# A change to a kernel

A Trainium2 kernel in raw Bass. Each change is traced through the code before it is run; then its result is given, and at the end why.

## The inputs

From the reference program:

~~~python
kernel_name = 'mk_prb_d2_jaxref_r8_c2f5c0'
~~~

The reference program's inputs, by name, type and shape:

~~~text
L0_attn_x: float32 [4, 512, 256]
L0_attn_wq: float32 [256, 256]
L0_attn_bq: float32 [256]
L0_attn_wk: float32 [256, 256]
L0_attn_bk: float32 [256]
L0_attn_wv: float32 [256, 256]
L0_attn_bv: float32 [256]
L0_attn_wo: float32 [256, 256]
L0_attn_bo: float32 [256]
L0_ffn_router_weight: float32 [32, 256]
L0_ffn_e_bias: float32 [32]
L0_ffn_Wg: float32 [32, 176, 256]
L0_ffn_Wu: float32 [32, 176, 256]
L0_ffn_Wd: float32 [32, 256, 176]
L0_ffn_sWg: float32 [352, 256]
L0_ffn_sWu: float32 [352, 256]
L0_ffn_sWd: float32 [256, 352]
L1_attn_Wq: float32 [16, 256]
L1_attn_Wk: float32 [16, 256]
L1_attn_Wog: float32 [256, 256]
L1_attn_Wig: float32 [256, 256]
L1_attn_g_weight: float32 [256]
L1_ffn_gate_weight: float32 [8, 256]
L1_ffn_gate_w: float32 [8, 176, 256]
L1_ffn_up_w: float32 [8, 176, 256]
L1_ffn_down_w: float32 [8, 256, 176]
L1_ffn_sh_gate_w: float32 [352, 256]
L1_ffn_sh_up_w: float32 [352, 256]
L1_ffn_sh_down_w: float32 [256, 352]
~~~

## The kernel

This version passes the check below. Parts that the changes do not touch are left out, as marked.

~~~python
from contextlib import ExitStack
import numpy as np
import concourse.bass as bass
from concourse import mybir
F32 = mybir.dt.float32
F32R = mybir.dt.float32r
ALU = mybir.AluOpType
ACT = mybir.ActivationFunctionType
AX_X = mybir.AxisListType.X
P = 128
D = 256
KD = D // P
BATCH, SEQ = 4, 512
T = BATCH * SEQ
BLK = 512
NBLK = T // BLK
NT = T // P
HEAD = 16
LN_EPS = 1e-5
E0, G0, F0 = 32, 8, 176
TOPG0, TOPK0, SCALE0 = 4, 8, 2.5
E1, G1, F1 = 8, 4, 176
TOPG1, TOPK1 = 2, 2
# ... lines 24 to 30 left out
C_ID, C_HEADS, C_CAUSAL, C_START, C_TRI = 0, P, 2 * P, 3 * P, 3 * P + SEQ
C_ALL = C_TRI + G0 * G0 + G1 * G1 + E1 * E1 + 2
C_EPS, C_TINY = C_ALL - 2, C_ALL - 1
C_HSEL = C_ALL
# ... lines 35 to 43 stand in the diff
class Phase:
    def __init__(self, layer, half, first):
        self.layer, self.half, self.first = layer, half, first
# ... lines 47 to 51 left out
        self.last = first + self.tiles
# ... lines 53 to 59 left out
def build(nc, x_t, x_nat, w_attn, vecs, rows, consts, w_gla, moe0, moe1, expand0, expand1, out_t):
    with ExitStack() as ctx:
        def sb(name, shape, dt=F32):
            return ctx.enter_context(nc.sbuf_tensor(name, shape, dt))
        def sem(name):
            return ctx.enter_context(nc.semaphore(name))
        banks = ctx.enter_context(nc.psum_tensor("banks", [P, 8, BLK], F32))
        bank = [banks[:, i, :] for i in range(8)]
        x = sb("x", [P, KD, T])
        xn = sb("xn", [P, KD, T])
        xn_hi = sb("xn_hi", [P, KD, T], F32R)
# ... lines 71 to 84 stand in the diff
        wo_hi = sb("wo_hi", [P, KD, D], F32R)
        wo_lo = sb("wo_lo", [P, KD, D], F32R)
# ... lines 87 to 94 left out
        gate = sb("gate", [P, 2, BLK])
# ... lines 96 to 105 stand in the diff
        top = sb("top", [P, NT, 8])
        tot = sb("tot", [P, NT, 1])
        comb = sb("comb", [P, NT, KC0])
        comb_t = sb("comb_t", [KC0, T], F32R)
        with ExitStack() as own0:
            def sb0(name, shape, dt=F32):
                return own0.enter_context(nc.sbuf_tensor(name, shape, dt))
            w0_raw = sb0("w0_raw", [P, KD, 4 * D])
# ... lines 114 to 130 stand in the diff
        og_hi = sb("og_hi", [P, KD, 2 * D], F32R)
# ... lines 132 to 143 left out
        def f(ap):
            return ap.bitcast(F32)
        x_in = [sem(f"x_in{c}") for c in range(NBLK)]
        const_in = sem("const_in")
        small_in = sem("small_in")
# ... lines 149 to 155 left out
        norm_tp = sem("norm_tp")
        normed = sem("normed")
        norm_hi = sem("norm_hi")
        norm_lo = sem("norm_lo")
        small_hi_done = sem("small_hi_done")
        small_lo_done = sem("small_lo_done")
        logits_done = sem("logits_done")
        score_done = sem("score_done")
# ... lines 164 to 167 left out
        kv_biased = sem("kv_biased")
        kv_min = sem("kv_min")
        kv_exped = sem("kv_exped")
        kv_full = sem("kv_full")
        kv_hi_done = sem("kv_hi_done")
# ... lines 173 to 180 stand in the diff
        state_mm = sem("state_mm")
        state_masked = sem("state_masked")
        state_hi_done = sem("state_hi_done")
        state_lo_done = sem("state_lo_done")
        ratio_mm = sem("ratio_mm")
        attn_nat = sem("attn_nat")
        attn_tp = sem("attn_tp")
        state_clear = sem("state_clear")
        attn_done = sem("attn_done")
# ... lines 190 to 207 left out
        gla_act = sem("gla_act")
# ... lines 209 to 234 left out
        def blk(c):
            return slice(c * BLK, (c + 1) * BLK)
# ... lines 237 to 253 stand in the diff
                sp.dma_start(w_raw[:, n % 2, :], src[m]).then_inc(raw_in[n % 2], 16)
                sp.dma_start(e_raw[0:ph.kc, n % 2, :], sel[m]).then_inc(raw_in[n % 2], 16)
            for ph in PHASES:
                if ph.layer == 1 and ph.half == 0:
                    sp.wait_ge(attn_done, BATCH)
# ... lines 259 to 288 left out
        def _(pool):
            nc.gpsimd.memset(mean_w[:], 1.0 / D)
            nc.gpsimd.memset(ones[:], 1.0)
            nc.gpsimd.memset(state[:], 0.0).then_inc(const_made, 1)
# ... lines 293 to 321 stand in the diff
            last.then_inc(pool_chain, 1)
            pool.wait_ge(small_in, 32)
# ... lines 324 to 354 left out
        def _(pe):
            def three(out, w, wsl, m, msl, start, stop):
                (wh, wl), (mh, ml) = w, m
                pe.matmul(out, wh[wsl], mh[msl], start=start, stop=False, skip_group_check=True)
                pe.matmul(out, wh[wsl], ml[msl], start=False, stop=False, skip_group_check=True)
                return pe.matmul(out, wl[wsl], mh[msl], start=False, stop=stop, skip_group_check=True)
            XN = (xn_hi, xn_lo)
# ... lines 362 to 372 left out
            def to_width(layer, c):
                q = NBLK * layer + c
                pe.wait_ge(nat_normed, q + 1)
                if c >= 2:
                    pe.wait_ge(normed, q - 1)
# ... lines 378 to 391 stand in the diff
                pe.wait_ge(comb_done, layer + 1)
                for c in range(NBLK):
                    if c >= 2:
                        pe.wait_ge(comb_t_done, NBLK * layer + c - 1)
                    for j in range(4):
                        mm = pe.transpose(bank[c % 2][0:kc, j * P:(j + 1) * P],
                                          comb[:, 4 * c + j, 0:kc], cst[:, C_ID:C_ID + P])
                    mm.then_inc(comb_tp, 1)
# ... lines 400 to 406 stand in the diff
                    pe.wait_ge(kv_biased, t - 1)
                for k in range(KD):
                    mm = three(bank[t % 2][:], XN, (everything, k, slice(t * P, t * P + P)),
                               W0, (everything, k, slice(D, 3 * D)), k == 0, k == 1)
                mm.then_inc(kv_mm, 1)
# ... lines 412 to 418 stand in the diff
                    for k in range(KD):
                        mm = three(bank[2 + m][:], W0, (everything, k, slice(m * P, m * P + P)),
                                   XN, (everything, k, blk(b)), k == 0, k == 1)
                    mm.then_inc(q_mm, 1)
            def state_product(t):
                b, j, r = t // 4, t % 4, t % KV_RING
                pe.wait_ge(kv_lo_done, t + 1)
                if t == 0:
                    pe.wait_ge(normed, NBLK)
                if j == 0 and b >= 1:
                    pe.wait_ge(state_masked, 2 * b)
                for hb in range(2):
# ... lines 431 to 448 stand in the diff
                for k in range(KD):
                    for j in range(4):
                        mm = pe.transpose(bank[2 + k][:, j * P:(j + 1) * P], a_nat[:, j // 2, j % 2, k * P:(k + 1) * P],
# ... lines 452 to 478 stand in the diff
                pe.wait_ge(gu_lo_done, tile + 1)
# ... lines 480 to 503 left out
            def experts(ph, begin):
# ... lines 505 to 515 left out
                for u in range(2 * (t0 + 2 * ph.pairs), 2 * ph.last):
                    if u + 1 < 2 * ph.last:
                        unit_front(ph, 0, (u + 1) // 2, u + 1)
# ... lines 519 to 524 stand in the diff
                            if half == 1:
# ... lines 526 to 546 left out
            for c in range(NBLK):
# ... lines 548 to 565 stand in the diff
                    pe.wait_ge(v_done, i)
                for k in range(KD):
                    mm = pe.transpose(bank[0][:, k * P:(k + 1) * P],
# ... lines 569 to 604 left out
            def mean_square(c):
                pe.wait_ge(osq_done, c + 1)
                if c >= 1:
# ... lines 608 to 615 stand in the diff
                if u >= 4:
                    pe.wait_ge(go_silu, u - 3)
                for k in range(KD):
                    three(to[:], OG, (everything, k, slice(D + m * P, D + m * P + P)),
                          XN, (everything, k, blk(c)), k == 0, False)
                pe.wait_ge(o_lo_done, c + 1)
                for k in range(KD):
# ... lines 623 to 628 stand in the diff
                pe.wait_ge(diag_done, c + 1)
                if c >= 1:
# ... lines 631 to 639 stand in the diff
            experts(PHASES[2], begin1(0))
            experts(PHASES[3], begin1(1))
        @block.scalar
        def _(act):
# ... lines 644 to 654 left out
            def norm(layer):
                norm_std(layer, 0)
                norm_std(layer, 1)
                for c in range(NBLK):
                    norm_parts(layer, c)
                    if c + 2 < NBLK:
# ... lines 661 to 672 stand in the diff
                    act.wait_ge(state_mm, t - KV_RING + 1)
                nc.scalar.copy(kv_hi[:, t % KV_RING, 0:2 * D], kv[:, t % KV_RING, :]).then_inc(kv_hi_done, 1)
            def state_h(u):
                act.wait_ge(state_masked, u + 1)
                if u >= 2:
                    act.wait_ge(ratio_mm, u // 2 * 2)
                nc.scalar.copy(state_hi[:, u % 2, :], state[:, u % 2, :]).then_inc(state_hi_done, 1)
            def attn_evac(b):
                act.wait_ge(attn_tp, b + 1)
# ... lines 682 to 731 stand in the diff
                if needed(4 * i + 2 * tb - 2):
                    act.wait_ge(up_mm, 4 * i + (2 * tb - 2))
                nc.scalar.copy(e_sel[0:ph.kc, par, :], e_raw[0:ph.kc, par, :]).then_inc(gu_hi_done, 1)
                nc.scalar.copy(w_gu_hi[:, par, :], w_raw[:, par, 0:2 * D]).then_inc(gu_hi_done, 1)
# ... lines 736 to 777 left out
            nc.scalar.activation(rec_q[:], bank[0][:], ACT.Silu).then_inc(gla_act, 1)
            act.wait_ge(gla_kq_mm, 2)
# ... lines 780 to 787 stand in the diff
                    act.wait_ge(o_mm, i - 1)
                nc.scalar.copy(v_nat[:, i % 2, :], bank[0][:, 0:D]).then_inc(v_done, 1)
# ... lines 790 to 800 left out
            for i in range(NCH):
# ... lines 802 to 807 stand in the diff
                if c >= 2:
                    act.wait_ge(ms_mm, c - 1)
                nc.scalar.activation(square[:, c % 2], xn[:, :, blk(c)], ACT.Square).then_inc(osq_done, 1)
                if c >= 2:
# ... lines 812 to 825 stand in the diff
        @block.vector
        def _(dve):
            links = [0]
            def link(ins):
                links[0] += 1
                ins.then_inc(chain, 1)
                dve.wait_ge(chain, links[0])
# ... lines 833 to 835 left out
            def norm_stats(layer, c):
# ... lines 837 to 841 left out
                for j in range(4):
                    last = v.bn_stats(bn[:, 4 * c + j, :], tokens(layer, c, j))
                link(last)
                for j in range(4):
                    last = v.bn_aggr(mean_var[:, 4 * c + j, :], bn[:, 4 * c + j, :])
# ... lines 847 to 853 stand in the diff
                dve.wait_ge(std_done, q + 1)
                link(v.reciprocal(rstd[:, 4 * c:4 * c + 4], rstd[:, 4 * c:4 * c + 4]))
# ... lines 856 to 862 stand in the diff
# ... lines 863 to 870 left out
                norm_low(NBLK * layer + NBLK - 1, NBLK - 1)
            def norm_low(q, c):
# ... lines 873 to 894 stand in the diff
                four = pick[:].rearrange("p t (g a b) -> p t g a b", g=G0, a=2)
                hi, lo = pair[0][:, 0], pair[0][:, 1]
                v.tensor_tensor(hi, four[:, :, :, :, 0], four[:, :, :, :, 1], ALU.max)
# ... lines 898 to 925 stand in the diff
            def kv_bias_min(t):
                dve.wait_ge(kv_mm, t + 1)
                if t >= KV_RING:
# ... lines 929 to 939 stand in the diff
                dve.wait_ge(state_mm, 4 * b + 4)
                if u >= 2:
                    dve.wait_ge(state_lo_done, u - 1)
                v.tensor_tensor(state[:, hb, hb * P:hb * P + P], bank[4 + hb][:, hb * P:hb * P + P], heads, ALU.mult)
                own = C_HSEL + hb * (D // HEAD)
                v.tensor_scalar(state[:, hb, D:SW], cst[:, own:own + D // HEAD], bank[4 + hb][:, D:D + 1], None,
                                ALU.mult).then_inc(state_masked, 1)
            def state_low(u):
                dve.wait_ge(state_hi_done, u + 1)
                if u >= 2:
                    dve.wait_ge(ratio_mm, u // 2 * 2)
                v.tensor_tensor(state_lo[:, u % 2, :], state[:, u % 2, :], f(state_hi[:, u % 2, :]),
                                ALU.subtract).then_inc(state_lo_done, 1)
            def ratio(u):
# ... lines 954 to 963 left out
                last.then_inc(attn_nat, 1)
            def attn_low(c):
# ... lines 966 to 1015 stand in the diff
# ... lines 1016 to 1075 left out
            for c in range(2, 4):
# ... lines 1077 to 1087 stand in the diff
            link(v.tensor_tensor(first, decay, starts, ALU.mult))
            link(v.tensor_tensor(decay, decay, first, ALU.subtract))
# ... lines 1090 to 1100 left out
            for b in range(BATCH):
                r = slice(32 * b, 32 * b + 32)
# ... lines 1103 to 1126 stand in the diff
                    dve.wait_ge(o_mm, i - 1)
                v.tensor_tensor(sc[:, i % 2, :], bank[2][:, 0:P], cst[:, C_CAUSAL:C_CAUSAL + P],
                                ALU.mult).then_inc(sc_done, 1)
            def chunk_state(i):
# ... lines 1131 to 1134 left out
                v.scalar_tensor_tensor(out=s_st[:, (i + 1) % 2, :], in0=s_st[:, i % 2, :],
                                       scalar=run[:, (i + 1) * CH - 1:(i + 1) * CH], in1=bank[3][:, 0:D],
                                       op0=ALU.mult, op1=ALU.add).then_inc(s_done, 1)
            chunk_scores(0)
            for i in range(NCH):
# ... lines 1140 to 1145 stand in the diff
                link(v.reciprocal(r, r))
# ... lines 1147 to 1171 left out
    for hb in range(2):
# ... lines 1173 to 1175 left out
    at = C_TRI
# ... lines 1177 to 1202 left out
def kernel(**inputs):
# ... lines 1204 to 1206 left out
    vecs = np.zeros((P, V_ALL), np.float32)
    for at, name in ((V_BQ, "L0_attn_bq"), (V_BO, "L0_attn_bo"), (V_GW, "L1_attn_g_weight")):
# ... lines 1209 to 1215 stand in the diff
        "w_attn": _by_partition(np.concatenate([a[f"L0_attn_w{n}"].T for n in "qkvo"], axis=1)),
        "vecs": vecs,
# ... lines 1218 to 1236 left out
~~~

## The check

Each version is built for the chip and then run in the instruction-level simulator with its race detector on. The run must end, and the outputs must be finite and agree with the reference within bounds. A version can fail by a data race, a semaphore race, a deadlock, NaN or inf, wrong values, a read of memory that it has not written, or a refusal by the build. The simulator fills memory that was never written with NaN and refuses most reads of bytes that still belong to an earlier tile.

## Change 1, to the kernel above

~~~diff
--- before.py
+++ after.py
@@ -35,9 +35,10 @@
 C_ALL += 2 * (D // HEAD)
 TINY = 1e-8
 V_BQ, V_BO, V_GW, V_ROUTE0 = 0, 2, 4, 6
-V_ROUTE1 = V_ROUTE0 + KD * E0
-V_ALL = V_ROUTE1 + KD * E1
-KV_RING = 3
+V_ROUTE1 = V_ROUTE0 + KD * P
+V_ALL = V_ROUTE1 + KD * P
+KV_RING = 4
+KV_LAG = 3
 SW = D + D // HEAD
 R_BKV, R_EB = 0, 2 * D
 R_ALL = R_EB + E0
@@ -71,14 +72,17 @@
         xn_lo = sb("xn_lo", [P, KD, T], F32R)
         square = sb("square", [P, 2, KD, BLK])
         std = sb("std", [P, 2, BLK])
-        nat = square[:].rearrange("p a k (h d) -> p a (k h) d", d=D)
+        x_tok = x[:].rearrange("p k (c j d) -> p (k c) j d", c=2, d=D)
+        turned = square[:].rearrange("p a k (h d) -> p a (k h) d", d=D)
+        def nat(layer, c):
+            return x_tok[:, c] if layer == 0 else turned[:, c % 2]
         bn = sb("bn", [P, NT, 6])
         mean_var = sb("mean_var", [P, NT, 2])
         rstd = sb("rstd", [P, NT])
         cst = sb("cst", [P, C_ALL])
         vec = sb("vec", [P, V_ALL])
         row = sb("row", [P, R_ALL])
-        mean_w = sb("mean_w", [P, 2])
+        mean_w = sb("mean_w", [P, P])
         ones = sb("ones", [P, P])
         a_hi = sb("a_hi", [P, KD, 2, BLK], F32R)
         a_lo = sb("a_lo", [P, KD, 2, BLK], F32R)
@@ -96,10 +100,13 @@
         h_hi = sb("h_hi", [P, 2, BLK], F32R)
         h_lo = sb("h_lo", [P, 2, BLK], F32R)
         q_exp = gate
+        state_hi, state_lo = (h[:].rearrange("p a n -> p (a n)")[:, 0:2 * SW].rearrange("p (h n) -> p h n", h=2)
+                              for h in (h_hi, h_lo))
+        a_nat = std[:].rearrange("p u (r n) -> p u r n", r=2)
         score = sb("score", [P, NT, E0])
         pick = sb("pick", [P, NT, E0])
         rep = sb("rep", [P, NT, E0])
-        pair = [gate[:, n, :].rearrange("p (j t g a) -> p j t g a", j=2, t=NT, g=G0) for n in range(2)]
+        pair = [std[:, n, :].rearrange("p (j t g a) -> p j t g a", j=2, t=NT, g=G0) for n in range(2)]
         group = sb("group", [P, NT, G0])
         compare = [square[:, n].rearrange("p k n -> p (k n)") for n in range(2)]
         rank = sb("rank", [P, NT, G0])
@@ -114,17 +121,14 @@
             w0_hi = sb0("w0_hi", [P, KD, 3 * D], F32R)
             w0_lo = sb0("w0_lo", [P, KD, 3 * D], F32R)
             kv = sb0("kv", [P, KV_RING, 2 * D])
-            kv_exp = sb0("kv_exp", [P, KV_RING, D])
+            kv_exp = sb0("kv_exp", [P, 2, D])
             kv_hi = sb0("kv_hi", [P, KV_RING, 2 * D + 2], F32R)
             kv_lo = sb0("kv_lo", [P, KV_RING, 2 * D + 2], F32R)
             qf = sb0("qf", [P, 2, BLK])
             q_hi = sb0("q_hi", [P, 2, BLK], F32R)
             q_lo = sb0("q_lo", [P, 2, BLK], F32R)
             state = sb0("state", [P, 2, SW])
-            state_hi = sb0("state_hi", [P, 2, SW], F32R)
-            state_lo = sb0("state_lo", [P, 2, SW], F32R)
             inv = sb0("inv", [P, 2, 2, D // HEAD])
-            a_nat = sb0("a_nat", [P, 2, 2, D])
         w1_raw = sb("w1_raw", [P, KD, 2 * HEAD + 2 * D])
         kq_hi = sb("kq_hi", [P, KD, 2, BATCH, P], F32R)
         kq_lo = sb("kq_lo", [P, KD, 2, BATCH, P], F32R)
@@ -173,8 +177,6 @@
         kv_lo_done = sem("kv_lo_done")
         q_mm = sem("q_mm")
         q_biased = sem("q_biased")
-        q_min = sem("q_min")
-        q_exped = sem("q_exped")
         q_full = sem("q_full")
         q_hi_done = sem("q_hi_done")
         q_lo_done = sem("q_lo_done")
@@ -237,17 +239,17 @@
         @block.sync
         def _(sp):
             def tokens_in(c):
-                sp.dma_start(nat[:, c % 2], x_nat[blk(c), :].rearrange("(j p) d -> p j d", p=P))\
+                sp.dma_start(x_tok[:, c], x_nat[blk(c), :].rearrange("(j p) d -> p j d", p=P))\
                     .then_inc(x_in[c], 16)
             tokens_in(0)
             sp.dma_start(cst[:], consts).then_inc(const_in, 16)
             tokens_in(1)
             sp.dma_start(vec[:], vecs).then_inc(const_in, 16)
             sp.dma_start(row[:], rows.partition_broadcast(P)).then_inc(const_in, 16)
+            for c in range(2, NBLK):
+                tokens_in(c)
             sp.dma_start(w0_raw[:], w_attn).then_inc(small_in, 16)
-            for c in range(2, NBLK):
-                sp.wait_ge(norm_tp, c - 1)
-                tokens_in(c)
+            sp.wait_ge(norm_tp, NBLK)
             sp.dma_start(x[:], x_t).then_inc(x_t_in, 16)
             def load_tile(ph, n, m):
                 src, sel = ((moe0, expand0), (moe1, expand1))[ph.layer]
@@ -293,29 +295,32 @@
             nc.gpsimd.memset(f(kv_hi[:, :, 2 * D:2 * D + 2]), 1.0).then_inc(const_made, 1)
             nc.gpsimd.memset(f(kv_lo[:, :, 2 * D:2 * D + 2]), 0.0).then_inc(const_made, 1)
             nc.gpsimd.memset(f(zero[:]), 0.0).then_inc(const_made, 1)
-            pool.wait_ge(small_hi_done, 2)
-            nc.gpsimd.tensor_tensor(w0_lo[:], w0_raw[:, :, 0:3 * D], f(w0_hi[:]), ALU.subtract)\
-                .then_inc(small_lo_done, 1)
-            nc.gpsimd.tensor_tensor(wo_lo[:], w0_raw[:, :, 3 * D:4 * D], f(wo_hi[:]), ALU.subtract)\
-                .then_inc(small_lo_done, 1)
+            pool.wait_ge(small_in, 16)
+            parts = ((w0_hi[:, :, D:3 * D], w0_lo[:, :, D:3 * D], w0_raw[:, :, D:3 * D]),
+                     (w0_hi[:, :, 0:D], w0_lo[:, :, 0:D], w0_raw[:, :, 0:D]),
+                     (wo_hi[:], wo_lo[:], w0_raw[:, :, 3 * D:4 * D]))
+            for n, (hi, lo, raw) in enumerate(parts):
+                nc.gpsimd.tensor_copy(hi, raw).then_inc(small_hi_done, 1)
+                pool.wait_ge(small_hi_done, n + 1)
+                nc.gpsimd.tensor_tensor(lo, raw, f(hi), ALU.subtract).then_inc(small_lo_done, 1)
             def kv_low(t):
                 pool.wait_ge(kv_hi_done, t + 1)
                 if t >= KV_RING:
                     pool.wait_ge(state_mm, t - KV_RING + 1)
                 nc.gpsimd.tensor_tensor(kv_lo[:, t % KV_RING, 0:2 * D], kv[:, t % KV_RING, :],
                                         f(kv_hi[:, t % KV_RING, 0:2 * D]), ALU.subtract).then_inc(kv_lo_done, 1)
-            for b in range(BATCH):
-                kv_low(4 * b)
-                kv_low(4 * b + 1)
+            def q_low(b):
                 for m in range(2):
-                    u = 2 * b + m
-                    pool.wait_ge(q_hi_done, u + 1)
+                    pool.wait_ge(q_hi_done, 2 * b + m + 1)
                     if b >= 1:
                         pool.wait_ge(ratio_mm, 2 * b)
                     nc.gpsimd.tensor_tensor(q_lo[:, m, :], qf[:, m, :], f(q_hi[:, m, :]),
                                             ALU.subtract).then_inc(q_lo_done, 1)
-                kv_low(4 * b + 2)
-                kv_low(4 * b + 3)
+            for t in range(NT + 2):
+                if t < NT:
+                    kv_low(t)
+                if t % 4 == 1 and t >= 4:
+                    q_low(t // 4 - 1)
             pool.wait_ge(attn_done, BATCH)
             for z in (q_bd[:], k_bd[:], e_bd[:], f(kq_hi[:]), f(kq_lo[:])):
                 last = nc.gpsimd.memset(z, 0.0)
@@ -378,14 +383,17 @@
                 for k in range(KD):
                     for j in range(4):
                         mm = pe.transpose(bank[4 + 2 * (c % 2) + k][:, j * P:(j + 1) * P],
-                                          nat[:, c % 2, j, k * P:(k + 1) * P], cst[:, C_ID:C_ID + P])
+                                          nat(layer, c)[:, j, k * P:(k + 1) * P], cst[:, C_ID:C_ID + P])
                 mm.then_inc(norm_tp, 1)
-            def logits(layer):
+            def logits(layer, first, c):
                 n_e, v0 = ((E0, V_ROUTE0), (E1, V_ROUTE1))[layer]
-                for t in range(NT):
+                pe.wait_ge(normed, NBLK * layer + c + 1)
+                for t in range(4 * c, 4 * c + 4):
+                    to = bank[first + t // 8]
+                    at = t % 8 * n_e
                     for k in range(KD):
-                        mm = pe.matmul(bank[7][:, t * n_e:(t + 1) * n_e], xn[:, k, t * P:(t + 1) * P],
-                                       vec[:, v0 + k * n_e:v0 + (k + 1) * n_e], start=k == 0, stop=k == 1)
+                        mm = pe.matmul(to[:, at:at + P], xn[:, k, t * P:(t + 1) * P],
+                                       vec[:, v0 + k * P:v0 + (k + 1) * P], start=k == 0, stop=k == 1)
                 mm.then_inc(logits_done, 1)
             def combine_transposes(layer):
                 kc = (KC0, KC1)[layer]
@@ -400,7 +408,10 @@
             pe.wait_ge(const_in, 48)
             for c in range(NBLK):
                 to_width(0, c)
-            pe.wait_ge(small_lo_done, 2)
+                if c >= 1:
+                    logits(0, 2, c - 1)
+            logits(0, 2, NBLK - 1)
+            pe.wait_ge(small_lo_done, 1)
             def kv_product(t):
                 pe.wait_ge(norm_lo, t // 4 + 1)
                 if t >= 2:
@@ -412,7 +423,7 @@
             def query_product(b):
                 for m in range(2):
                     u = 2 * b + m
-                    if u >= 2:
+                    if b >= 1:
                         pe.wait_ge(q_biased, u - 1)
                     if b >= 2:
                         pe.wait_ge(attn_done, b - 1)
@@ -431,18 +442,17 @@
                     mm = three(bank[4 + hb][:, 0:D + 2], (kv_hi, kv_lo), (everything, r, slice(hb * P, hb * P + P)),
                                (kv_hi, kv_lo), (everything, r, slice(D, 2 * D + 2)), j == 0, j == 3)
                 mm.then_inc(state_mm, 1)
-            def ratio_product(b):
-                pe.wait_ge(state_lo_done, 2 * b + 2)
-                pe.wait_ge(q_lo_done, 2 * b + 2)
-                for u in (2 * b, 2 * b + 1):
-                    if u >= 1:
-                        pe.wait_ge(attn_nat, u)
-                    for r in range(2):
-                        toks = slice(((2 * u + r) % 4) * P, ((2 * u + r) % 4 + 1) * P)
-                        for hb in range(2):
-                            mm = three(bank[6 + r][:, 0:SW], (q_hi, q_lo), (everything, hb, toks),
-                                       (state_hi, state_lo), (everything, hb, everything), hb == 0, hb == 1)
-                    mm.then_inc(ratio_mm, 1)
+            def ratio_product(u):
+                pe.wait_ge(state_lo_done, u // 2 * 2 + 2)
+                pe.wait_ge(q_lo_done, u // 2 * 2 + 2)
+                if u >= 1:
+                    pe.wait_ge(attn_nat, u)
+                for r in range(2):
+                    toks = slice(((2 * u + r) % 4) * P, ((2 * u + r) % 4 + 1) * P)
+                    for hb in range(2):
+                        mm = three(bank[6 + r][:, 0:SW], (q_hi, q_lo), (everything, hb, toks),
+                                   (state_hi, state_lo), (everything, hb, everything), hb == 0, hb == 1)
+                mm.then_inc(ratio_mm, 1)
             def attn_turn(b):
                 pe.wait_ge(attn_nat, 2 * b + 2)
                 pe.wait_ge(q_biased, min(2 * b + 4, 2 * BATCH))
@@ -452,27 +462,26 @@
                                           cst[:, C_ID:C_ID + P])
                 mm.then_inc(attn_tp, 1)
             pe.wait_ge(const_made, 4)
-            for b in range(BATCH):
-                for j in range(4):
-                    t = 4 * b + j
+            for t in range(NT + 6):
+                b, j = t // 4, t % 4
+                if t < NT:
                     kv_product(t)
-                    if t >= 1:
-                        state_product(t - 1)
-                    if j == 1:
-                        if b >= 1:
-                            ratio_product(b - 1)
-                        query_product(b)
-                        if b == 0:
-                            pe.wait_ge(normed, NBLK)
-                            logits(0)
-                            pe.wait_ge(score_done, 1)
-                    if j == 2 and b >= 1:
-                        attn_turn(b - 1)
-            state_product(NT - 1)
-            ratio_product(BATCH - 1)
-            attn_turn(BATCH - 1)
-            pe.wait_ge(kv_biased, NT)
-            combine_transposes(0)
+                if j == 0 and b >= 2:
+                    ratio_product(2 * (b - 2) + 1)
+                if KV_LAG <= t < NT + KV_LAG:
+                    state_product(t - KV_LAG)
+                if j == 0 and 1 <= b <= BATCH:
+                    if b == 1:
+                        pe.wait_ge(score_done, 1)
+                        pe.wait_ge(small_lo_done, 2)
+                    query_product(b - 1)
+                if j == 1 and b >= 2:
+                    attn_turn(b - 2)
+                if j == 2 and b == BATCH:
+                    pe.wait_ge(kv_biased, NT)
+                    combine_transposes(0)
+                if j == 3 and b >= 1:
+                    ratio_product(2 * (b - 1))
             def unit_front(ph, i, tb, ub):
                 par, s, u, tile = tb % 2, ub % 2, 4 * i + ub, 2 * i + tb
                 toks = blk(2 * ph.half + s)
@@ -519,6 +528,7 @@
                     unit_down(ph, 0, u // 2, u, last=u // 2 == ph.last - 1)
             def begin0(half):
                 def go():
+                    pe.wait_ge(small_lo_done, 3)
                     pe.wait_ge(attn_lo_done, 2 * half + 2)
                     for m in range(KD):
                         for s in range(2):
@@ -548,18 +558,17 @@
                 to_width(1, c)
                 if c + 2 < NBLK:
                     to_tokens(c + 2)
-            pe.wait_ge(normed, 2 * NBLK)
-            logits(1)
             pe.wait_ge(norm_lo, 2 * NBLK)
-            pe.wait_ge(small_lo_done, 3 + BATCH)
+            pe.wait_ge(small_lo_done, 4 + BATCH)
             for w in range(2):
                 for b in range(BATCH):
                     for k in range(KD):
                         mm = three(bank[w][:], KQ, (everything, k, w, b, everything),
                                    XN, (everything, k, blk(b)), b == 0 and k == 0, b == 3 and k == 1)
                 mm.then_inc(gla_kq_mm, 1)
+            for c in range(NBLK):
+                logits(1, 6, c)
             pe.wait_ge(gla_ready, 1)
-            pe.wait_ge(score_done, 2)
             def chunk_front(i):
                 pe.wait_ge(chunk_in, i + 1)
                 if i >= 1:
@@ -608,8 +617,8 @@
                     pe.wait_ge(rms_std, c)
                 for j in range(4):
                     for k in range(KD):
-                        mm = pe.matmul(bank[6][:, j:j + 1], square[:, c % 2, k, j * P:(j + 1) * P],
-                                       mean_w[:, 0:1], start=k == 0, stop=k == 1)
+                        mm = pe.matmul(bank[6][:, j * P:(j + 1) * P], square[:, c % 2, k, j * P:(j + 1) * P],
+                                       mean_w[:], start=k == 0, stop=k == 1)
                 mm.then_inc(ms_mm, 1)
             def gate_product(c, m):
                 u, to = 2 * c + m, bank[4 + m - 2 * (c % 2)]
@@ -623,6 +632,7 @@
                     mm = three(to[:], OG, (everything, k, slice(m * P, m * P + P)),
                                (a_hi, a_lo), (everything, k, c % 2, everything), False, k == 1)
                 mm.then_inc(go_mm, 1)
+            pe.wait_ge(score_done, 2)
             mean_square(0)
             for c in range(NBLK):
                 gate_product(c, 0)
@@ -631,9 +641,10 @@
                     pe.wait_ge(y_done, c)
                 pe.matmul(bank[7][:], ones[:], std[:, c % 2, :], start=True, stop=True).then_inc(spread_mm, 1)
                 gate_product(c, 1)
+                if c == 1:
+                    combine_transposes(1)
                 if c + 1 < NBLK:
                     mean_square(c + 1)
-            combine_transposes(1)
             pe.wait_ge(comb_t_done, 2 * NBLK)
             pe.wait_ge(go_silu, 2 * NBLK)
             pe.wait_ge(y_done, NBLK)
@@ -661,12 +672,12 @@
                         norm_std(layer, c + 2)
             act.wait_ge(const_in, 48)
             norm(0)
-            act.wait_ge(small_in, 16)
-            nc.scalar.copy(w0_hi[:], w0_raw[:, :, 0:3 * D]).then_inc(small_hi_done, 1)
-            nc.scalar.copy(wo_hi[:], w0_raw[:, :, 3 * D:4 * D]).then_inc(small_hi_done, 1)
+            act.wait_ge(logits_done, NBLK)
+            nc.scalar.activation(score[:].rearrange("p (b t) e -> p b (t e)", b=2),
+                                 banks[:, 2:4, 0:8 * E0], ACT.Sigmoid).then_inc(score_done, 1)
             def kv_e(t):
                 act.wait_ge(kv_min, t + 1)
-                nc.scalar.activation(kv_exp[:, t % KV_RING, :], kv_exp[:, t % KV_RING, :], ACT.Exp).then_inc(kv_exped, 1)
+                nc.scalar.activation(kv_exp[:, t % 2, :], kv_exp[:, t % 2, :], ACT.Exp).then_inc(kv_exped, 1)
             def kv_h(t):
                 act.wait_ge(kv_full, t + 1)
                 if t >= KV_RING:
@@ -682,50 +693,45 @@
                 nc.scalar.copy(xn[:, :, blk(b)], banks[:, 2:4, :]).then_inc(attn_done, 1)
             def attn_high(c):
                 nc.scalar.copy(a_hi[:, :, c % 2, :], xn[:, :, blk(c)]).then_inc(attn_hi_done, 1)
-            def queries_exp(b):
+            def queries_elu(b):
                 for m in range(2):
-                    act.wait_ge(q_min, 2 * b + m + 1)
-                    nc.scalar.activation(q_exp[:, m, :], q_exp[:, m, :], ACT.Exp).then_inc(q_exped, 1)
+                    act.wait_ge(q_mm, 2 * b + m + 1)
+                    if b >= 1:
+                        act.wait_ge(q_lo_done, 2 * b + m - 1)
+                    bq = vec[:, V_BQ + m:V_BQ + m + 1]
+                    nc.scalar.activation(q_exp[:, m, :], bank[2 + m][:], ACT.Exp, bias=bq)
+                    nc.scalar.activation(qf[:, m, :], bank[2 + m][:], ACT.Relu, bias=bq).then_inc(q_biased, 1)
             def queries_high(b):
                 for m in range(2):
                     act.wait_ge(q_full, 2 * b + m + 1)
                     if b >= 1:
                         act.wait_ge(ratio_mm, 2 * b)
                     nc.scalar.copy(q_hi[:, m, :], qf[:, m, :]).then_inc(q_hi_done, 1)
-            kv_e(0)
-            for b in range(BATCH):
-                kv_e(4 * b + 1)
-                kv_h(4 * b)
-                if b >= 1:
-                    for hb in range(2):
-                        state_h(2 * (b - 1) + hb)
-                kv_h(4 * b + 1)
-                queries_exp(b)
-                if b == 0:
-                    act.wait_ge(logits_done, 1)
-                    nc.scalar.activation(score[:].rearrange("p t e -> p (t e)"), bank[7][:], ACT.Sigmoid)\
-                        .then_inc(score_done, 1)
-                kv_e(4 * b + 2)
-                queries_high(b)
-                kv_e(4 * b + 3)
-                kv_h(4 * b + 2)
-                if b >= 1:
-                    attn_evac(b - 1)
-                if b + 1 < BATCH:
-                    kv_e(4 * b + 4)
-                kv_h(4 * b + 3)
-            for hb in range(2):
-                state_h(2 * (BATCH - 1) + hb)
-            attn_evac(BATCH - 1)
-            act.wait_ge(attn_done, BATCH)
-            for c in range(2):
-                attn_high(c)
             def comb_copy(layer):
                 kc = (KC0, KC1)[layer]
                 for c in range(NBLK):
                     act.wait_ge(comb_tp, NBLK * layer + c + 1)
                     nc.scalar.copy(comb_t[0:kc, blk(c)], bank[c % 2][0:kc, :]).then_inc(comb_t_done, 1)
-            comb_copy(0)
+            for t in range(NT + 6):
+                b, j = t // 4, t % 4
+                if j == 3 and b >= 1:
+                    for hb in range(2):
+                        state_h(2 * (b - 1) + hb)
+                if t < NT:
+                    kv_e(t)
+                if 1 <= t <= NT:
+                    kv_h(t - 1)
+                if j == 0 and 1 <= b <= BATCH:
+                    queries_elu(b - 1)
+                if j == 1 and 1 <= b <= BATCH:
+                    queries_high(b - 1)
+                if j == 1 and b >= 2:
+                    attn_evac(b - 2)
+                if j == 2 and b == BATCH:
+                    comb_copy(0)
+            act.wait_ge(attn_done, BATCH)
+            for c in range(2):
+                attn_high(c)
             def split_gu(ph, i, tb):
                 par = tb % 2
                 act.wait_ge(raw_in[par], 32 * i + 32 * (tb // 2 + 1))
@@ -780,8 +786,6 @@
             nc.scalar.activation(rec_k[:], bank[1][:], ACT.Sigmoid).then_inc(gla_act, 1)
             act.wait_ge(gla_act, 2)
             nc.scalar.activation(std[:, 0, :], rec_k[:], ACT.Sigmoid, scale=-1.0).then_inc(gla_act, 1)
-            act.wait_ge(score_done, 2)
-            nc.scalar.activation(pick[:, :, 0:E1], score[:, :, 0:E1], ACT.Exp).then_inc(gla_act, 1)
             def chunk_act(i):
                 act.wait_ge(v_tp, i + 1)
                 if i >= 2:
@@ -802,6 +806,9 @@
                 chunk_act(i)
                 if i >= 1:
                     o_out(i - 1)
+                if i == 1:
+                    act.wait_ge(score_done, 2)
+                    nc.scalar.activation(pick[:, :, 0:E1], score[:, :, 0:E1], ACT.Exp).then_inc(gla_act, 1)
             o_out(NCH - 1)
             act.wait_ge(o_done, NCH)
             for c in range(NBLK):
@@ -812,14 +819,15 @@
                     act.wait_ge(go_mm, 2 * (c - 1))
                 nc.scalar.copy(a_hi[:, :, c % 2, :], xn[:, :, blk(c)]).then_inc(o_hi_done, 1)
                 act.wait_ge(ms_mm, c + 1)
-                nc.scalar.activation(rstd[:, 4 * c:4 * c + 4], bank[6][:, 0:4], ACT.Sqrt,
+                nc.scalar.activation(rstd[:, 4 * c:4 * c + 4], bank[6].rearrange("p (j n) -> p j n", j=4)[:, :, 0], ACT.Sqrt,
                                      bias=cst[:, C_EPS:C_EPS + 1]).then_inc(rms_std, 1)
                 for m in range(KD):
                     act.wait_ge(go_mm, 2 * c + m + 1)
                     if c >= 1 and m == 0:
                         act.wait_ge(y_done, c)
                     nc.scalar.activation(q_exp[:, m, :], bank[4 + m - 2 * (c % 2)][:], ACT.Silu).then_inc(go_silu, 1)
-            comb_copy(1)
+                if c == 1:
+                    comb_copy(1)
             act.wait_ge(y_done, NBLK)
             experts(PHASES[2])
             experts(PHASES[3])
@@ -847,7 +855,7 @@
                 last.then_inc(var_done, 1)
             def tokens(layer, c, j):
                 if layer == 0:
-                    return nat[:, c % 2, j, :]
+                    return nat(0, c)[:, j, :]
                 return bank[2 * (c % 2) + j // 2][:, (j % 2) * D:(j % 2 + 1) * D]
             def norm_apply(layer, c):
                 q = NBLK * layer + c
@@ -856,7 +864,7 @@
                 if layer == 1 and c >= 2:
                     dve.wait_ge(norm_tp, q - 1)
                 for j in range(4):
-                    last = v.tensor_scalar(nat[:, c % 2, j, :], tokens(layer, c, j), mean_var[:, 4 * c + j, 0:1],
+                    last = v.tensor_scalar(nat(layer, c)[:, j, :], tokens(layer, c, j), mean_var[:, 4 * c + j, 0:1],
                                            rstd[:, 4 * c + j:4 * c + j + 1], ALU.subtract, ALU.mult)
                 last.then_inc(nat_normed, 1)
             def norm(layer):
@@ -873,22 +881,33 @@
                 dve.wait_ge(norm_hi, q + 1)
                 v.tensor_tensor(xn_lo[:, :, blk(c)], xn[:, :, blk(c)], f(xn_hi[:, :, blk(c)]),
                                 ALU.subtract).then_inc(norm_lo, 1)
-            def rank_below(values, n, tri, limit, out):
+            def wide(n, values=None):
                 a, b = (c[:, 0:NT * n * n].rearrange("p (t a b) -> p t a b", t=NT, a=n) for c in compare)
-                own = values.unsqueeze(3).to_broadcast([P, NT, n, n])
-                other = values.unsqueeze(2).to_broadcast([P, NT, n, n])
+                if values is None:
+                    return a, b
+                return a, b, values.unsqueeze(3).to_broadcast([P, NT, n, n]), \
+                    values.unsqueeze(2).to_broadcast([P, NT, n, n])
+            def rank_compare(values, n, tri):
+                a, b, own, other = wide(n, values)
                 v.tensor_tensor(a, other, own, ALU.is_gt)
                 link(v.tensor_tensor(b, other, own, ALU.is_equal))
+            def rank_ties(values, n, tri):
+                a, b = wide(n)
                 link(v.tensor_tensor(b, b, tri.rearrange("p (a b) -> p a b", b=n).unsqueeze(1)
                                      .to_broadcast([P, NT, n, n]), ALU.mult))
                 link(v.tensor_tensor(a, a, b, ALU.add))
-                link(v.tensor_reduce(rank[:, :, 0:n], a, AX_X, ALU.add))
+            def rank_count(n, limit, out):
+                link(v.tensor_reduce(rank[:, :, 0:n], wide(n)[0], AX_X, ALU.add))
                 link(v.tensor_scalar(out, rank[:, :, 0:n], float(limit), None, ALU.is_lt))
+            def rank_below(values, n, tri, limit, out):
+                rank_compare(values, n, tri)
+                rank_ties(values, n, tri)
+                rank_count(n, limit, out)
             def combine_parts(w, n_e):
                 link(v.tensor_copy(comb[:, :, 0:n_e].bitcast(F32R), w))
                 v.tensor_tensor(comb[:, :, n_e:2 * n_e], w, comb[:, :, 0:n_e], ALU.subtract)
                 v.memset(comb[:, :, 2 * n_e:2 * n_e + 1], 1.0).then_inc(comb_done, 1)
-            def route0():
+            def route_groups():
                 dve.wait_ge(score_done, 1)
                 eb = row[:, R_EB:R_EB + E0].unsqueeze(1).to_broadcast([P, NT, E0])
                 link(v.tensor_tensor(pick[:], score[:], eb, ALU.add))
@@ -898,28 +917,42 @@
                 link(v.tensor_tensor(lo, four[:, :, :, :, 0], four[:, :, :, :, 1], ALU.min))
                 one, two, three_ = pair[1][:, 0, :, :, 0], pair[1][:, 0, :, :, 1], pair[1][:, 1, :, :, 0]
                 v.tensor_tensor(one, hi[:, :, :, 0], hi[:, :, :, 1], ALU.max)
-                link(v.tensor_tensor(two, hi[:, :, :, 0], hi[:, :, :, 1], ALU.min))
+                v.tensor_tensor(two, hi[:, :, :, 0], hi[:, :, :, 1], ALU.min)
                 link(v.tensor_tensor(three_, lo[:, :, :, 0], lo[:, :, :, 1], ALU.max))
                 link(v.tensor_tensor(two, two, three_, ALU.max))
                 link(v.tensor_tensor(group[:], one, two, ALU.add))
-                rank_below(group[:], G0, cst[:, C_TRI:C_TRI + G0 * G0], TOPG0, group[:])
+            def route_mask():
                 link(v.tensor_tensor(pick[:].rearrange("p t (g e) -> p t g e", g=G0),
                                      pick[:].rearrange("p t (g e) -> p t g e", g=G0),
                                      group[:].unsqueeze(3).to_broadcast([P, NT, G0, E0 // G0]), ALU.mult))
                 for t in range(NT):
                     m = v.max(top[:, t, :], pick[:, t, :])
                 link(m)
+            def route_pick():
                 for t in range(NT):
                     m = v.match_replace(rep[:, t, :], top[:, t, :], pick[:, t, :], -3e38)
                 link(m)
+            def route_choose():
                 link(v.tensor_tensor(rep[:], rep[:], pick[:], ALU.not_equal))
                 link(v.tensor_tensor(rep[:], rep[:], score[:], ALU.mult))
                 link(v.tensor_reduce(tot[:, :, 0], rep[:], AX_X, ALU.add))
+            def route_scale():
                 link(v.tensor_scalar(tot[:], tot[:], 1e-20, None, ALU.add))
                 link(v.reciprocal(tot[:], tot[:]))
                 link(v.tensor_tensor(rep[:], rep[:], tot[:].to_broadcast([P, NT, E0]), ALU.mult))
                 link(v.tensor_scalar(rep[:], rep[:], SCALE0, None, ALU.mult))
-                combine_parts(rep[:], E0)
+            group_order = (group[:], G0, cst[:, C_TRI:C_TRI + G0 * G0])
+            route0 = {
+                0: route_groups,
+                1: lambda: rank_compare(*group_order),
+                2: lambda: rank_ties(*group_order),
+                3: lambda: rank_count(G0, TOPG0, group[:]),
+                5: route_mask,
+                6: route_pick,
+                7: route_choose,
+                9: route_scale,
+                10: lambda: combine_parts(rep[:], E0),
+            }
             norm(0)
             dve.wait_ge(const_in, 48)
             kv_bias = row[:, R_BKV:R_BKV + 2 * D]
@@ -929,11 +962,11 @@
                     dve.wait_ge(kv_lo_done, t - KV_RING + 1)
                 v.tensor_tensor(kv[:, t % KV_RING, :], bank[t % 2][:], kv_bias, ALU.add).then_inc(kv_biased, 1)
                 dve.wait_ge(kv_biased, t + 1)
-                v.tensor_scalar(kv_exp[:, t % KV_RING, :], kv[:, t % KV_RING, 0:D], 0.0, None, ALU.min).then_inc(kv_min, 1)
+                v.tensor_scalar(kv_exp[:, t % 2, :], kv[:, t % KV_RING, 0:D], 0.0, None, ALU.min).then_inc(kv_min, 1)
             def kv_elu(t):
                 dve.wait_ge(kv_exped, t + 1)
                 v.scalar_tensor_tensor(out=kv[:, t % KV_RING, 0:D], in0=kv[:, t % KV_RING, 0:D], scalar=0.0,
-                                       in1=kv_exp[:, t % KV_RING, :], op0=ALU.max, op1=ALU.add).then_inc(kv_full, 1)
+                                       in1=kv_exp[:, t % 2, :], op0=ALU.max, op1=ALU.add).then_inc(kv_full, 1)
             def mask_state(u):
                 b, hb = u // 2, u % 2
                 heads = cst[:, C_HEADS:C_HEADS + P]
@@ -966,50 +999,31 @@
                 dve.wait_ge(attn_hi_done, c + 1)
                 v.tensor_tensor(a_lo[:, :, c % 2, :], xn[:, :, blk(c)], f(a_hi[:, :, c % 2, :]),
                                 ALU.subtract).then_inc(attn_lo_done, 1)
-            def queries_bias(b):
-                for m in range(2):
-                    u = 2 * b + m
-                    dve.wait_ge(q_mm, u + 1)
-                    if b >= 1:
-                        dve.wait_ge(q_lo_done, u - 1)
-                    v.tensor_scalar(qf[:, m, :], bank[2 + m][:], vec[:, V_BQ + m:V_BQ + m + 1], None,
-                                    ALU.add).then_inc(q_biased, 1)
+            def queries_elu(b):
                 for m in range(2):
                     dve.wait_ge(q_biased, 2 * b + m + 1)
-                    v.tensor_scalar(q_exp[:, m, :], qf[:, m, :], 0.0, None, ALU.min).then_inc(q_min, 1)
-            def queries_elu(b):
-                for m in range(2):
-                    dve.wait_ge(q_exped, 2 * b + m + 1)
-                    v.scalar_tensor_tensor(out=qf[:, m, :], in0=qf[:, m, :], scalar=0.0,
-                                           in1=q_exp[:, m, :], op0=ALU.max, op1=ALU.add).then_inc(q_full, 1)
-            def head_states(b):
-                for hb in range(2):
-                    mask_state(2 * b + hb)
-                for hb in range(2):
-                    state_low(2 * b + hb)
-            kv_bias_min(0)
-            for b in range(BATCH):
-                kv_bias_min(4 * b + 1)
-                kv_elu(4 * b)
-                if b >= 1:
-                    head_states(b - 1)
-                kv_elu(4 * b + 1)
-                if b >= 1:
-                    ratio(2 * b - 2)
-                    ratio(2 * b - 1)
-                queries_bias(b)
-                kv_bias_min(4 * b + 2)
-                queries_elu(b)
-                kv_bias_min(4 * b + 3)
-                kv_elu(4 * b + 2)
-                if b + 1 < BATCH:
-                    kv_bias_min(4 * b + 4)
-                kv_elu(4 * b + 3)
-                if b == 1:
-                    route0()
-            head_states(BATCH - 1)
-            ratio(2 * BATCH - 2)
-            ratio(2 * BATCH - 1)
+                    v.scalar_tensor_tensor(out=qf[:, m, :], in0=q_exp[:, m, :], scalar=1.0,
+                                           in1=qf[:, m, :], op0=ALU.min, op1=ALU.add).then_inc(q_full, 1)
+            for t in range(NT + 6):
+                b, j = t // 4, t % 4
+                if j == 3 and b >= 1:
+                    for hb in range(2):
+                        state_low(2 * (b - 1) + hb)
+                if j == 0 and b >= 2:
+                    ratio(2 * (b - 2))
+                if t < NT:
+                    kv_bias_min(t)
+                if 1 <= t <= NT:
+                    kv_elu(t - 1)
+                if j == 0 and b >= 2:
+                    ratio(2 * (b - 2) + 1)
+                if j == 1 and 1 <= b <= BATCH:
+                    queries_elu(b - 1)
+                if j == 2 and b >= 1:
+                    for hb in range(2):
+                        mask_state(2 * (b - 1) + hb)
+                if t in route0:
+                    route0[t]()
             for c in range(2):
                 attn_low(c)
             def split_gu(i, tb):
@@ -1077,11 +1091,6 @@
                 attn_low(c)
             experts(PHASES[1])
             norm(1)
-            dve.wait_ge(logits_done, 2)
-            lg = bank[7][:, 0:NT * E1].rearrange("p (t e) -> p t e", e=E1)
-            w8 = score[:, :, 0:E1]
-            link(v.tensor_reduce(tot[:, :, 0], lg, AX_X, ALU.max))
-            v.tensor_tensor(w8, lg, tot[:].to_broadcast([P, NT, E1]), ALU.subtract).then_inc(score_done, 1)
             dve.wait_ge(gla_act, 3)
             decay, first = std[:, 0, :], std[:, 1, :]
             starts = cst[:, C_START:C_START + SEQ]
@@ -1103,24 +1112,45 @@
                 for dst, src in ((q_bd, rec_q[:]), (k_bd, rec_k[:]), (e_bd, decay)):
                     cp = v.tensor_copy(dst[r, :, b, :], src[r, :].rearrange("p (c s) -> p c s", s=CH))
             cp.then_inc(gla_ready, 1)
-            dve.wait_ge(gla_act, 4)
             ex = pick[:, :, 0:E1]
-            link(v.tensor_reduce(tot[:, :, 0], ex, AX_X, ALU.add))
-            link(v.reciprocal(tot[:], tot[:]))
-            link(v.tensor_tensor(ex, ex, tot[:].to_broadcast([P, NT, E1]), ALU.mult))
             two = ex.rearrange("p t (g e) -> p t g e", g=G1)
-            gr = group[:, :, 0:G1]
-            link(v.tensor_tensor(gr, two[:, :, :, 0], two[:, :, :, 1], ALU.max))
+            gr, masked, sel = group[:, :, 0:G1], rep[:, :, 0:E1], rep[:, :, E1:2 * E1]
             t1 = C_TRI + G0 * G0
-            rank_below(gr, G1, cst[:, t1:t1 + G1 * G1], TOPG1, gr)
-            masked = rep[:, :, 0:E1]
-            link(v.tensor_tensor(masked.rearrange("p t (g e) -> p t g e", g=G1), two,
-                                 gr.unsqueeze(3).to_broadcast([P, NT, G1, E1 // G1]), ALU.mult))
-            t1 += G1 * G1
-            sel = rep[:, :, E1:2 * E1]
-            rank_below(masked, E1, cst[:, t1:t1 + E1 * E1], TOPK1, sel)
-            link(v.tensor_tensor(masked, masked, sel, ALU.mult))
-            combine_parts(masked, E1)
+            group_order1 = (gr, G1, cst[:, t1:t1 + G1 * G1])
+            expert_order1 = (masked, E1, cst[:, t1 + G1 * G1:t1 + G1 * G1 + E1 * E1])
+            def softmax_less_max():
+                dve.wait_ge(logits_done, 2 * NBLK)
+                w8 = score[:, :, 0:E1]
+                for h in range(2):
+                    last = v.tensor_copy(w8[:, 8 * h:8 * h + 8],
+                                         bank[6 + h][:, 0:8 * E1].rearrange("p (t e) -> p t e", e=E1))
+                link(last)
+                link(v.tensor_reduce(tot[:, :, 0], w8, AX_X, ALU.max))
+                v.tensor_tensor(w8, w8, tot[:].to_broadcast([P, NT, E1]), ALU.subtract).then_inc(score_done, 1)
+            def softmax_divide():
+                dve.wait_ge(gla_act, 4)
+                link(v.tensor_reduce(tot[:, :, 0], ex, AX_X, ALU.add))
+                link(v.reciprocal(tot[:], tot[:]))
+                link(v.tensor_tensor(ex, ex, tot[:].to_broadcast([P, NT, E1]), ALU.mult))
+                link(v.tensor_tensor(gr, two[:, :, :, 0], two[:, :, :, 1], ALU.max))
+            def mask_groups():
+                link(v.tensor_tensor(masked.rearrange("p t (g e) -> p t g e", g=G1), two,
+                                     gr.unsqueeze(3).to_broadcast([P, NT, G1, E1 // G1]), ALU.mult))
+            def mask_experts():
+                rank_count(E1, TOPK1, sel)
+                link(v.tensor_tensor(masked, masked, sel, ALU.mult))
+            route1 = {
+                0: softmax_less_max,
+                2: softmax_divide,
+                3: lambda: rank_compare(*group_order1),
+                4: lambda: rank_ties(*group_order1),
+                5: lambda: rank_count(G1, TOPG1, gr),
+                6: mask_groups,
+                7: lambda: rank_compare(*expert_order1),
+                8: lambda: rank_ties(*expert_order1),
+                9: mask_experts,
+                10: lambda: combine_parts(masked, E1),
+            }
             def chunk_scores(i):
                 dve.wait_ge(sc_mm, i + 1)
                 if i >= 2:
@@ -1140,6 +1170,8 @@
                 if i + 1 < NCH:
                     chunk_scores(i + 1)
                 chunk_state(i)
+                if i in route1:
+                    route1[i]()
             for c in range(NBLK):
                 dve.wait_ge(rms_std, c + 1)
                 r = rstd[:, 4 * c:4 * c + 4]
@@ -1209,7 +1241,8 @@
         vecs[:, at:at + KD] = a[name].reshape(KD, P).T
     for at, name in ((V_ROUTE0, "L0_ffn_router_weight"), (V_ROUTE1, "L1_ffn_gate_weight")):
         w = _by_partition(a[name].T)
-        vecs[:, at:at + w.shape[1] * w.shape[2]] = w.reshape(P, -1)
+        for k in range(KD):
+            vecs[:, at + k * P:at + k * P + w.shape[2]] = w[:, k]
     data = {
         "x_nat": a["L0_attn_x"].reshape(T, D),
         "x_t": _by_partition(a["L0_attn_x"].reshape(T, D).T),
~~~

### Trace

**Step 1, the hunks.**
- Constants: `V_ROUTE1`, `V_ALL` padded to 128 columns per k; `KV_RING = 4`, `KV_LAG = 3`.
- Layer 0 `nat` becomes `x_tok` over `x`; layer 1 keeps `square`. `mean_w` is [P,P].
- `state_hi/lo` move onto `h_hi/h_lo`, `a_nat` and `pair` onto `std`; `kv_exp` has 2 slots.
- `q_min`, `q_exped` go.
- SP: four token loads unthrottled; `x_t` waits for `norm_tp` 4.
- Pool: makes the hi and lo weight halves in three parts; `kv_low`, `q_low` reordered.
- PE: logits per block, banks 2,3 then 6,7, 128 columns each; flat attention loop; `small_lo_done` waits 1, 2, 3, 4+BATCH; `score_done` 2 moved before `mean_square`; `combine_transposes(1)` at c==1.
- ACT: sigmoid over two banks, `queries_elu`, flat loop, Exp at chunk 1, `comb_copy(1)` at c==1.
- DVE: routing cut into pieces inside both loops.
- Host: padded `vecs`.

**Step 2, `x_tok`.** "p k (c j d) -> p (k c) j d", c=2, d=256 gives j=4 and four slots of 1024; the merged strides are 2048 and 1024, so it is legal. DVE normalises in place, same addresses. Can the `x_t` load overwrite a slot still being transposed? `sp.wait_ge(norm_tp, NBLK)` requires the fourth block's last transpose, so no.

**Step 3, wide logits.** Layer 0: t=7 writes columns 224..351 of bank 2, t=8 starts bank 3 at 0. Each t spills 96 columns of zero products to the right, and t+1 starts at +32 with start=True. Does a start damage an earlier sum? The Trainium skill's PSUM page says it clears bits, not data, and the earlier pair is complete by then. Ascending t leaves every 32-column result intact. Layer 1: at = 0..56, results in columns 0..63 of banks 6 and 7, as DVE's two copies read them. The host places `w[:, k]` at `at + k * P` in a zeroed array, matching `v0 + k * P`. `vec` is covered by `const_in` 48 and `xn` by `normed`.

**Step 4, the banks of logits.** Banks 2,3 in layer 0: `to_width` uses 4..7 and kv uses 0,1. ACT reads after `logits_done` 4; the first query write waits for `score_done` 1. Layer 1: are banks 6,7 still holding the c=3 transposes? PE first waits for `norm_lo` 8, whose producer follows the normalisation of every block. Afterwards DVE reads them at chunk 0 and `mean_square(0)` follows `score_done` 2. Chunk work visibly uses banks 0, 2 and 3; lines 569 to 604 are left out, so its other banks are not settled.

**Step 5, weights.** Part 0 covers D:3D, enough for `kv_product` behind `small_lo_done` 1. Part 1 is queries, waited as 2; part 2 is wo, waited as 3 in `begin0`. Pool waits on `small_hi_done` n+1 between its own instructions, which the GPSIMD page asks for across cores. The total rises by one and 3+BATCH becomes 4+BATCH. Whether lines 324 to 354 wait on `small_hi_done` by count is not printed; a third increment would make an old wait for 3 early.

**Step 6, kv ring.** Trip t=4: bias writes kv[0] after `kv_lo_done` 1, so tile 0 is split. `kv_h(4)` and `kv_low(4)` wait for `state_mm` 1. `kv_exp` slot t%2: `kv_elu(t-2)` runs on DVE in trip t-1, before min(t). Progress: `state_product(t-3)` needs `kv_lo_done` t-2, fed by `kv_h(t-3)` in ACT trip t-2. No later trip is needed.

**Step 7, state and ratios.** Batch 0: products 0..3 at PE trips 3..6; mask at DVE trip 6 waits for `state_mm` 4; `state_product(4)` at PE trip 7 waits for `state_masked` 2. `state_h` and `state_low` are first in trip 7, ahead of PE's `ratio_product(0)` that waits for `state_lo_done` 2. Its `q_lo_done` 2 comes from Pool trip 5, fed by ACT trips 4 and 5. `ratio_product(1)` at trip 8 waits for `attn_nat` 1, given by DVE's `ratio(0)` ahead of bias(8); kv product 8 precedes it on PE, so neither stalls the other. Last: mask 6,7 at trip 18, low at 19, `ratio_product(6)` at 19, 7 at 20, turn 3 at 21. The range NT+6 = 22 reaches all of them.

**Step 8, queries.** exp(q+b) and relu(q+b); DVE forms min(exp,1)+relu, which is elu+1 for either sign. Can `q_exp` be rewritten while DVE reads it? ACT waits for `q_lo_done` 2b+m-1, downstream of the previous `q_full` for that m. `q_biased` is on the second ACT instruction; the queue is strict FIFO. `attn_turn(b-2)` at 4b+1 waits for `q_biased` min(2b, 8), so query banks 2,3 have been read; `query_product(2)` waits for `attn_done` 1.

**Step 9, aliases.** `pair` on `std` is used in trip 0 only; `a_nat` is written from trip 8, behind DVE's `link` waits. `std` has 512 = 2·16·8·2 floats per half. State takes 544 of 1024 floats in `h_hi`; `ratio_mm` precedes `attn_done`, hence the experts. `compare` on `square` no longer meets layer 0 tokens. Reuse of `a_nat` depends on the left-out `ratio` lines; `attn_turn(0)` at trip 9 precedes `ratio(2)` at trip 12 on paper.

**Step 10, space.** `own0` changes by +2048 −1024 +4112 −4352 −4096 = −3312 bytes; permanent tensors gain 1728+504 = 2232. The peak falls if it is inside `own0`; if it is in the later tensors it rises 2232. The total cannot be formed.

**Step 11, routing pieces.** Route 0 keys 0..10 keep the old data order, and `comb_done` comes at 10 before the transposes at 18. The dropped link on `two` is harmless: `three_` does not read it, and its link precedes the max. Route 1: subtraction at chunk 0, Exp at ACT chunk 1, division at chunk 2, with no backward need. `square` is rewritten by ACT only after `o_done` 16; the later chunk scores follow route piece 10 on DVE. `NCH` must exceed 10: four batches of 32-row chunks over 512 tokens suggest 16.

**Step 12, the tail.** `combine_transposes(1)` at c==1 waits for `comb_t_done` 5; ACT reaches `comb_copy(1)` after `go_mm` 4 and `y_done` 1, both already issued by PE's earlier work. `mean_square(2)` comes later and waits for `osq_done` 3, after the copy. The strided [P,4] read takes column 0 of each 128 group of bank 6, each holding the mean.

**Step 13, weighing.** No fault appears in the printed lines. The riskiest new access is DVE's late read of banks 6,7 while chunks run; its close on the far side is `pe.wait_ge(score_done, 2)` before `mean_square(0)`, with unseen chunk banks as residue. Next come unseen `small_hi_done` counts and space. The forecast is a pass.

Verdict before the run: it passes the check (chance of passing: 80 in 100).

### Result

The version passed the check.

## Why change 1 passed

A near version deadlocked:

~~~text
DeadlockException: Deadlock detected!
simulate(): machine quiescent with 14 timeline(s) still parked — deadlock:
  Core 0: ACT waits for PE, PE waits for ACT.
  The program has branches, so an instruction said to be still to come may never run.
  Core 0: ACT is stuck at I-3166 (TensorCopy, kernel.py:714): comb_tp (Sem123) is 4 and must be >= 5. PE I-2030 (Matmult, kernel.py:405) would add 1, but comes 12 instructions after I-2017, where PE is stuck; 3 more instructions would add to it.
  Core 0: PE is stuck at I-20
~~~

From that version to this one:

~~~diff
--- before.py
+++ after.py
@@ -642,8 +642,8 @@
                 pe.matmul(bank[7][:], ones[:], std[:, c % 2, :], start=True, stop=True).then_inc(spread_mm, 1)
                 gate_product(c, 1)
+                if c == 1:
+                    combine_transposes(1)
                 if c + 1 < NBLK:
                     mean_square(c + 1)
-                if c == 1:
-                    combine_transposes(1)
             pe.wait_ge(comb_t_done, 2 * NBLK)
             pe.wait_ge(go_silu, 2 * NBLK)
~~~

The easiest place to break was the tail loop, where `comb_copy(1)` now sits inside ACT's trip c == 1. ACT starts trip 2 only after that copy. There it issues the Square that raises `osq_done` to 3. On PE, `mean_square(2)` begins with `pe.wait_ge(osq_done, c + 1)`, a wait for 3.

The passing version puts `if c == 1: combine_transposes(1)` before `mean_square(c + 1)`. PE therefore gives `comb_tp` 5 before it needs `osq_done` 3. ACT copies, raises `comb_t_done`, finishes the copies and goes on to the Square.

The near version has the two calls the other way round. Its message shows ACT at the copy: `comb_tp (Sem123) is 4 and must be >= 5`. Four is layer 0's count, and 5 is the first increment of `combine_transposes(1)`. The message puts that increment 12 instructions after I-2017, where PE is stuck. PE's semaphore is cut off; by the code it is likely `osq_done`, in `mean_square(2)`.

The deciding rule comes from the code: each engine passes its waits in program order, so the increment ACT needs must precede the PE wait that only ACT's later work can meet. The message confirms the cycle.

The trace in hindsight. The forecast was right. Step 12 decided it: it places the transposes before `mean_square(2)`, and that call's wait for `osq_done` 3 after the copy, which is exactly the order the near version reverses. Step 13 nevertheless ranked the read of banks 6 and 7 as riskiest.

Step 12's "both already issued by PE's earlier work" is unsupported for `y_done`: its increment is not printed, and PE itself waits for it at c == 1.

Steps 4, 5, 9, 10 and 11 rested partly on left-out lines: chunk banks, `small_hi_done` counts, `ratio`, the space total, `NCH`. The pass settles these for the build and simulator only; a chip run is not run.

To carry over. When a copy and the transposes that feed it are moved into the middle of two engines' loops, check that the feeding instructions come before the first wait that only the copying engine's next trip can satisfy.
